# A change to a kernel

A Trainium2 kernel in raw Bass. Each change is traced through the code before it is run; then its result is given, and at the end why.

## The inputs

From the reference program:

~~~python
kernel_name = 'mk_metaformer_d4_conv_nchw96_r4_1760fa'
~~~

The reference program's inputs, by name, type and shape:

~~~text
x: float32 [16, 24, 56, 56]
L0_conv_w_qkv: float32 [24, 288]
L0_conv_pos_emb: float32 [169, 3]
L0_conv_w_out: float32 [96, 24]
L0_conv_b_out: float32 [24]
L0_ffn_W1: float32 [96, 24]
L0_ffn_b1: float32 [96]
L0_ffn_W2: float32 [24, 96]
L0_ffn_b2: float32 [24]
L1_conv_in_proj_w: float32 [96, 24]
L1_conv_conv2d_w: float32 [48, 1, 3, 3]
L1_conv_m_in_proj_w: float32 [96, 48]
L1_conv_m_conv1d_w: float32 [48, 1, 3]
L1_conv_m_conv1d_b: float32 [48]
L1_conv_m_x_proj_w: float32 [35, 48]
L1_conv_m_dt_proj_w: float32 [48, 3]
L1_conv_m_dt_proj_b: float32 [48]
L1_conv_m_A_log: float32 [48, 16]
L1_conv_m_D: float32 [48]
L1_conv_m_out_proj_w: float32 [48, 48]
L1_conv_out_proj_w: float32 [24, 48]
L1_ffn_W1: float32 [96, 24]
L1_ffn_b1: float32 [96]
L1_ffn_W2: float32 [24, 96]
L1_ffn_b2: float32 [24]
L2_conv_xw: float32 [64, 24]
L2_conv_xb: float32 [64]
L2_conv_bcw: float32 [128, 24]
L2_conv_bcb: float32 [128]
L2_conv_dw: float32 [64, 24]
L2_conv_db: float32 [64]
L2_conv_yw: float32 [64, 64]
L2_conv_yb: float32 [64]
L2_conv_mw: float32 [64, 256]
L2_conv_mb: float32 [64]
L2_conv_gw: float32 [64, 256]
L2_conv_gb: float32 [64]
L2_conv_ow: float32 [24, 64]
L2_conv_ob: float32 [24]
L2_ffn_W1: float32 [96, 24]
L2_ffn_b1: float32 [96]
L2_ffn_W2: float32 [24, 96]
L2_ffn_b2: float32 [24]
L3_conv_W_is: float32 [96, 24, 1, 3]
L3_conv_b_is: float32 [96]
L3_conv_W_ss: float32 [96, 24, 3]
L3_conv_b_ss: float32 [96]
L3_ffn_W1: float32 [96, 24]
L3_ffn_b1: float32 [96]
L3_ffn_W2: float32 [24, 96]
L3_ffn_b2: float32 [24]
~~~

## The kernel

This version passes the check below. Parts that the changes do not touch are left out, as marked.

~~~python
from contextlib import ExitStack
import numpy as np
import concourse.bass as bass
from concourse import mybir
F32 = mybir.dt.float32
BF16 = mybir.dt.bfloat16
F16 = mybir.dt.float16
E5M2 = mybir.dt.float8e5
U8 = mybir.dt.uint8
ALU = mybir.AluOpType
ACT = mybir.ActivationFunctionType
AX = mybir.AxisListType
# ... lines 13 to 20 left out
N = ROWS * SIDE
K = PIXELS // N
# ... lines 23 to 27 left out
BANK = 512
# ... lines 29 to 804 left out
def mamba_phase(nc, w, x, normed, mixed):
    with ExitStack() as ctx:
# ... lines 807 to 905 left out
        def done(i):
            return min(max(i, 0), ITEMS)
# ... lines 908 to 929 left out
        with nc.Block() as block:
# ... lines 931 to 1086 left out
            def _(pe):
# ... lines 1088 to 1123 left out
                def out_inner(r, m):
                    pe.wait_ge(yg_in[r % 2], 48 * (r // 2 + 1))
                    pe.wait_ge(silu_z, done(m + 1))
# ... lines 1127 to 1129 left out
                def out_outer(r, m):
                    pe.wait_ge(gated, r + 1)
                    reached(pe, bc_copied, done(m))
# ... lines 1133 to 1147 left out
                for j in range(FIRST, LAST):
                    front, inner, r = item(j + LEAD), item(j + LEAD - 1), by_one(j - LAG)
                    for k in range(6):
                        t = 6 * j + k - 1
                        if k == 3 and inner is not None:
                            reached(pe, taken, done(j - LAG))
# ... lines 1154 to 1161 left out
                        if k == 1 and front is not None:
                            reached(pe, silu_a, front)
                            reached(pe, silu_z, done(front - 1))
                            reached(pe, yi_copied, done(j - LAG))
                            project(front, 0)
                        if k == 2 and front is not None:
                            reached(pe, silu_b, front)
                            reached(pe, relued, done(front - 1))
# ... lines 1170 to 1515 left out
def four_scan_phase(nc, w, x, normed, mixed):
    with ExitStack() as ctx:
# ... lines 1518 to 1528 left out
        rest = buf.sbuf("rest", [P, N])
# ... lines 1530 to 1545 left out
        ps_in = [buf.psum(f"ps_in{i}", [P, BANK]) for i in range(4)]
# ... lines 1547 to 1551 left out
        (projected, sided, multiplied, fronted, turned, scanned, weighed, merged, sigmoided, gated,
         outed, resulted) = (buf.sem(n) for n in (
             "projected", "sided", "multiplied", "fronted", "turned", "scanned", "weighed", "merged",
             "sigmoided", "gated", "outed", "resulted"))
        U, DELTA, B_, C_ = range(4)
        counters = ((projected, 4), (sided, 4), (multiplied, 1), (fronted, 1), (turned, 1),
                    (scanned, DIRS), (weighed, DIRS), (merged, 1), (gated, 1), (outed, 1))
        def done(c, per_chunk=1):
            return (c + 3) * per_chunk
# ... lines 1561 to 1591 left out
        with nc.Block() as block:
            @block.sync
            def _(sp):
# ... lines 1595 to 1606 left out
                def load(f, k):
                    p = k % 2
                    sp.wait_ge(projected, done(f * K + k - 2, 4))
# ... lines 1610 to 1629 left out
            @block.tensor
            def _(pe):
                pe.wait_ge(weights_in, 11 * 16)
                for half in range(2):
                    rows = slice(64 * half, 64 * half + LAT)
                    pe.matmul(ps_in[0][rows, :], yw[:], merge_t.rearrange(
                        "m a d o -> m (a d o)"), start=True, stop=True)
                    for a in range(2):
                        for d in range(DIRS):
                            mm = pe.matmul(ps_in[1 + a][rows, 0:1], merge_t[:, a, d, :], yb[:],
                                           start=(d == 0), stop=(d == DIRS - 1))
                mm.then_inc(folded, 1)
                pe.wait_ge(prepared, 2)
                def tail(c, p):
                    pe.wait_ge(gated, done(c))
                    pe.wait_ge(resulted, c)
                    pe.matmul(ps_out[0:LAT, 0:N], w_out[:], prod[:], start=True, stop=True
                              ).then_inc(outed, 1)
                def slot(f, b, half, k, p, has_tail):
                    if f is not None:
                        c = f * K + k
                        pe.wait_ge(loaded[p], f * (K * 16) + (k // 2 * 32 + 32))
                        for i, read, count in (
                                (DELTA, sided, done(c - 1, 4) - 1), (U, multiplied, done(c - 1)),
                                (C_, sided, done(c - 1, 4)), (B_, fronted, done(c - 1))):
                            pe.wait_ge(read, count)
                            pe.matmul(ps_in[i][:, 0:N], w_in[:, i, :], xin[p][:, :, 1:SIDE + 1],
                                      start=True, stop=True).then_inc(projected, 1)
                    if b is None:
                        return
                    c = b * K + k
                    if has_tail:
                        tail(c - 1, 1 - p)
                    pe.wait_ge(gated, done(c - 1))
                    for n in range(DIRS):
                        pe.wait_ge(weighed, done(c - 1, DIRS) + (n + 1))
                        for rows, ps in zip((IMAGE_0, IMAGE_1), ps_merged):
                            mm = pe.matmul(ps[:, 0:N], w_merge[rows, n, :], products(n, p)[rows, :],
                                           start=(n == 0), stop=(n == DIRS - 1))
                    mm.then_inc(merged, 1)
                stages(pe, slot, tail)
            @block.scalar
            def _(act):
                act.wait_ge(weights_in, 11 * 16)
                act.wait_ge(prepared, 2)
                def open_gate(c, p):
                    act.wait_ge(merged, done(c))
                    act.wait_ge(gated, done(c - 1))
                    act.activation(gate[IMAGE_0], ps_merged[0][IMAGE_1, 0:N], ACT.Sigmoid,
                                   bias=merge_b[IMAGE_1, 1:2]).then_inc(opened, 1)
                    act.activation(gate[IMAGE_1], ps_merged[1][IMAGE_0, 0:N], ACT.Sigmoid,
                                   bias=merge_b[IMAGE_0, 1:2])
                    act.wait_ge(opened, c + 1)
                    act.activation(ps_merged[0][IMAGE_1, 0:N], ps_merged[1][IMAGE_1, 0:N],
                                   ACT.Identity, bias=merge_b[IMAGE_1, 0:1]
                                   ).then_inc(sigmoided, 1)
                def store(c, p):
                    act.wait_ge(outed, done(c))
                    reached(act, left, c * 32)
                    act.activation(result[:], ps_out[0:LAT, 0:N], ACT.Identity,
                                   bias=b_out[:, 0:1]).then_inc(resulted, 1)
                def tail(c, p):
                    open_gate(c, p)
                    store(c, p)
                def turn(c, half, k):
                    act.wait_ge(fronted, done(c))
                    act.activation(turned_rows("drive", half, k),
                                   ring(drive, half)[:, k * N:(k + 1) * N].rearrange(
                                       "p (y x) -> p y x", x=SIDE), ACT.Copy).then_inc(turned, 1)
                def slot(f, b, half, k, p, has_tail):
                    if f is not None and k > 0:
                        turn(f * K + k - 1, half, k - 1)
                    elif b is not None and k == 0:
                        turn(b * K + (K - 1), 1 - half, K - 1)
                    if has_tail:
                        open_gate(b * K + k - 1, 1 - p)
                    if f is not None:
                        c = f * K + k
                        at = slice(k * N, (k + 1) * N)
                        if not isinstance(f, int) or f > 1:
# ... lines 1710 to 1722 stand in the diff
                    if has_tail:
                        store(b * K + k - 1, 1 - p)
                stages(act, slot, tail)
            @block.vector
            def _(dve):
                dve.memset(xin[0][:], 0.0)
                dve.memset(xin[1][:], 0.0)
                for i, (sem, per_chunk) in enumerate(counters):
                    dve.memset(small[:, i:i + 1], 0.0).then_inc(sem, 2 * per_chunk)
                dve.memset(product_b[:], 0.0)
                dve.memset(zero[:], 0.0).then_inc(prepared, 1)
                dve.wait_ge(weights_in, 11 * 16)
                dve.wait_ge(folded, 1)
                dve.wait_ge(prepared, 1)
                for rows, other in ((IMAGE_0, IMAGE_1), (IMAGE_1, IMAGE_0)):
                    both = ps_in[0][rows, :].rearrange("i (a d o) -> i a d o", a=2, d=DIRS)
                    dve.tensor_copy(w_merge[rows, :, rows], both[:, 0])
                    dve.tensor_copy(w_merge[rows, :, other], both[:, 1])
                dve.tensor_tensor(merge_b[:, 0:1], merge_b[:, 0:1], ps_in[1][:, 0:1], ALU.add)
                dve.tensor_tensor(merge_b[:, 1:2], merge_b[:, 1:2], ps_in[2][:, 0:1], ALU.add
                                  ).then_inc(prepared, 1)
                dve.wait_ge(prepared, 2)
                dve.tensor_copy(product_b[IMAGE_0], merge_b[IMAGE_0, 0:1]).then_inc(prepared, 1)
                dve.wait_ge(prepared, 3)
                def tail(c, p):
                    dve.wait_ge(sigmoided, c + 1)
                    dve.wait_ge(outed, done(c - 1))
                    dve.scalar_tensor_tensor(prod[:], ps_merged[0][:, 0:N], product_b[:, 0:1],
                                             gate[:], ALU.add, ALU.mult).then_inc(gated, 1)
                def scan(c, half, k, p, n):
                    d = ORDER[n]
                    a, v = scan_order("decay", half, d, k), scan_order("drive", half, d, k)
                    out, before = h[p][:, n, :], zero[:]
                    if d not in FORWARD:
                        a, v, out = a[:, ::-1], v[:, ::-1], out[:, ::-1]
                    if k > 0:
                        last = N - 1 if d in FORWARD else 0
                        before = h[1 - p][:, n, last:last + 1]
                    dve.tensor_tensor_scan(out, a, v, before, ALU.mult, ALU.add
# ... lines 1762 to 1768 stand in the diff
                def drive_with(f, half, k, p):
                    c = f * K + k
                    dve.wait_ge(multiplied, done(c))
                    dve.wait_ge(projected, done(c, 4))
                    dve.tensor_tensor(ring(drive, half)[:, k * N:(k + 1) * N],
                                      ps_in[B_][:, 0:N], ub[:], ALU.mult
                                      ).then_inc(fronted, 1)
                def slot(f, b, half, k, p, has_tail):
                    if b is not None:
                        c = b * K + k
                        dve.wait_ge(fronted, done(b * K + (K - 1)))
                        dve.wait_ge(scanned, done(c - 1, DIRS))
                        dve.wait_ge(weighed, done(c - 2, DIRS))
                        for n in range(3):
                            if n == 2:
                                dve.wait_ge(turned, done(b * K + (K - 1)))
                            scan(c, 1 - half, k, p, n)
                    if has_tail:
                        tail(b * K + k - 1, 1 - p)
                    if f is not None:
                        share(f, k, p)
                    if b is not None:
                        scan(c, 1 - half, k, p, 3)
                    if f is not None:
                        drive_with(f, half, k, p)
                stages(dve, slot, tail)
            @block.gpsimd
            def _(pool):
                def slot(f, b, half, k, p, has_tail):
                    if b is None:
                        return
                    c = b * K + k
                    pool.wait_ge(merged, done(c - 2))
                    pool.wait_ge(sided, done(b * K + (K - 1), 4))
                    for n, d in enumerate(ORDER):
                        pool.wait_ge(scanned, done(c - 1, DIRS) + (n + 1))
                        if n == 1:
                            pool.wait_ge(merged, done(c - 1))
                        hd, out = h[p][:, n, :], products(n, p)[:, :]
                        if d not in FORWARD:
                            out = out[:, ::-1]
                        if d not in BY_ROW:
                            hd = hd.rearrange("p (x y) -> p x y", y=SIDE)
                            out = out.rearrange("p (x y) -> p x y", y=SIDE)
                        pool.tensor_tensor(out, hd, in_order(cs, 1 - half, d, k), ALU.mult
                                           ).then_inc(weighed, 1)
                stages(pool, slot, lambda c, p: None)
GATES = 4
PAIRED = GATES // 2
HALF_LANES = P // 2
LOADED = ((0, 10), (10, 30), (30, PAD))
def row_lstm_phase(nc, w, x, normed, mixed):
    with ExitStack() as ctx:
        buf = Buffers(nc, ctx, "lstm")
        w_x = buf.sbuf("w_x", [P, 2, PAIRED, P])
        w_h = buf.sbuf("w_h", [P, 3, PAIRED, P])
        biases = buf.sbuf("biases", [P, 2, 2])
        bias = buf.sbuf("bias", [P, 2])
        w_bias = buf.sbuf("w_bias", [P, P])
        ones = buf.sbuf("ones", [P, J * SIDE])
        xs = buf.sbuf("xs", [P, J, PAD, PAD])
        hs = buf.sbuf("hs", [P, J, SIDE + 1, PAD])
        cell = buf.sbuf("cell", [P, J, SIDE])
        new = [buf.sbuf(f"new{p}", [P, J, SIDE]) for p in range(2)]
        opened = [buf.sbuf(f"opened{p}", [P, 2, J, SIDE]) for p in range(2)]
        output = [buf.sbuf(f"output{p}", [P, J, SIDE]) for p in range(2)]
        kept = [buf.sbuf(f"kept{p}", [P, J, SIDE]) for p in range(2)]
        added = [buf.sbuf(f"added{p}", [P, J, SIDE]) for p in range(2)]
        squashed = [buf.sbuf(f"squashed{p}", [P, J, SIDE]) for p in range(2)]
        ps = [buf.psum(f"ps{p}", [P, PAIRED, 2, BANK]) for p in range(2)]
        x_weights_in, h_weights_in, biases_in, prepared, zeroed, stored, stored_last = (
            buf.sem(n) for n in ("x_weights_in", "h_weights_in", "biases_in", "prepared",
                                 "zeroed", "stored",
                                 "stored_last"))
        rows_in = [buf.sem(f"rows_in{part}") for part in range(len(LOADED))]
        summed, opens, tanhed, outputs, kepts, addeds, cells, squasheds, hidden = (
            buf.sem(n) for n in ("summed", "opens", "tanhed", "outputs", "kepts", "addeds",
                                 "cells", "squasheds", "hidden"))
        W = J * SIDE
        FORGET_INPUT, NEW_OUTPUT = 0, 1
        NEW, OUTPUT = 0, 1
        LANES = (slice(0, HALF_LANES), slice(HALF_LANES, P))
        def each_row(eng, row):
            row(0, 0)
            row(1, 1)
            with eng.Fori(1, SIDE // 2) as t:
                row(t * 2, 0)
                row(t * 2 + 1, 1)
        def load_rows(eng, part):
            first, end = LOADED[part]
            at = slice(first * PAD, end * PAD)
            for g in range(G):
                whole = J - (g == G - 1)
                eng.dma_start(
# ... lines 1863 to 1874 left out
        def store_row(eng, g, k, r, done):
            eng.dma_start(by_group[g, k][:, :, r * SIDE:(r + 1) * SIDE],
                          group_rows(hs, g)[:, :, bass.ds(k * ROWS + (r + 1), 1), 1:SIDE + 1
                                            ].rearrange("c j o q -> c j (o q)")
                          ).then_inc(done, 16)
        with nc.Block() as block:
# ... lines 1881 to 1937 left out
            def _(act):
# ... lines 1939 to 1941 left out
                def row(y, p):
                    act.wait_ge(summed, y * PAIRED + 1)
                    reached(act, cells, y)
                    act.activation(opened[p][:].rearrange("c h j q -> c h (j q)"),
                                   ps[p][:, FORGET_INPUT, :, 0:W], ACT.Sigmoid
# ... lines 1947 to 1953 left out
                    for half, lanes in enumerate(LANES):
                        other = LANES[1 - half]
                        op = act.activation(output[p][lanes].rearrange("c j q -> c (j q)"),
                                            ps[p][other, NEW_OUTPUT, half, 0:W], ACT.Sigmoid,
# ... lines 1958 to 2020 left out
    w.update(ff_w1=ff_w1, ff_w2=ff_w2, ff_b1=ff_b1, ff_b2=ff_b2)
# ... lines 2022 to 2143 left out
~~~

## The check

Each version is built for the chip and then run in the instruction-level simulator with its race detector on. The run must end, and the outputs must be finite and agree with the reference within bounds. A version can fail by a data race, a semaphore race, a deadlock, NaN or inf, wrong values, a read of memory that it has not written, or a refusal by the build. The simulator fills memory that was never written with NaN and refuses most reads of bytes that still belong to an earlier tile.

## Change 1, to the kernel above

~~~diff
--- before.py
+++ after.py
@@ -1710,13 +1710,13 @@
                             act.wait_ge(weighed, done((f - 1) * K - 1, DIRS))
                         act.wait_ge(multiplied, done(c - 1))
                         act.wait_ge(projected, done(c - 1, 4) + 1)
+                        act.activation(rest[:], ps_in[DELTA][:, 0:N], ACT.Sigmoid
+                                       ).then_inc(sided, 1)
                         act.activation(ring(decay, half)[:, at], ps_in[DELTA][:, 0:N],
                                        ACT.Sigmoid, scale=-1.0).then_inc(sided, 1)
                         act.activation(turned_rows("decay", half, k),
                                        ps_in[DELTA][:, 0:N].rearrange("p (y x) -> p y x", x=SIDE),
                                        ACT.Sigmoid, scale=-1.0).then_inc(sided, 1)
-                        act.activation(rest[:], ps_in[DELTA][:, 0:N], ACT.Sigmoid
-                                       ).then_inc(sided, 1)
                         act.wait_ge(projected, done(c - 1, 4) + 3)
                         act.activation(ring(cs, half)[:, at], ps_in[C_][:, 0:N], ACT.Copy
                                        ).then_inc(sided, 1)
@@ -1762,7 +1762,7 @@
                                            ).then_inc(scanned, 1)
                 def share(f, k, p):
                     c = f * K + k
-                    dve.wait_ge(sided, done(c - 1, 4) + 3)
+                    dve.wait_ge(sided, done(c - 1, 4) + 1)
                     dve.wait_ge(projected, done(c - 1, 4) + 2)
                     dve.tensor_tensor(ub[:], ps_in[U][:, 0:N], rest[:], ALU.mult
                                       ).then_inc(multiplied, 1)
~~~

### Trace

1. Hunks, in order.
 - Hunk 1, ScalarE slot: the Sigmoid of `ps_in[DELTA]` into `rest` moves ahead of the two `scale=-1.0` Sigmoids into `ring(decay, half)` and `turned_rows("decay", ...)`. Each still adds 1 to `sided`.
 - Hunk 2, VectorE `share`: the wait on `sided` drops from `done(c - 1, 4) + 3` to `done(c - 1, 4) + 1`. It touches `rest`, `ub`, `ps_in[U]`.

2. Counts. `done(c, per)` is (c+3)*per, and `sided` starts at 2*4 = 8 from the memset loop.
 - Chunk 0: rest makes 9, ring decay 10, turned decay 11, cs 12. `share` waits 8+1 = 9.
 - Chunk 1: rest makes 13, and the wait is 13.
 - Last chunk of item f, c = f*K+K-1: rest makes (c+2)*4+1, exactly the wait.
 The total per chunk stays 4, so no wait becomes unreachable.

3. Is `rest` ready when `share` reads it? The increment that brings `sided` to the awaited value is attached to the activation that writes `rest`. Overwriting `rest` in the next chunk follows `act.wait_ge(multiplied, done(c - 1))`, which still precedes the moved line. Both directions hold.

4. Can PE overwrite `ps_in[DELTA]` too early? PE waits `done(c - 1, 4) - 1` before the DELTA matmul: for c = 1 that is 11, after all three Sigmoids in either order. The C_ matmul waits 12, after the cs copy. The moved activation also stays behind `projected, done(c - 1, 4) + 1`, so its source has landed.

5. What else did the old +3 give VectorE? Formerly +1 was ring decay, +2 turned decay, +3 rest, so passing `share` proved that both decay copies of chunk c were written. The scans read `scan_order("decay", half, d, k)` and have no `sided` wait of their own. With +1, `share` of chunk c proves everything of chunk c-1 but only `rest` of chunk c. Within an item, chunks 0..K-2 are therefore proved by the next `share`; chunk K-1 is not.

6. Which waits stand before the scans of that item, at k = 0 with c = b*K?
 - `fronted, done(b * K + (K - 1))`: incremented by VectorE's own `drive_with`, which waits `multiplied` (VectorE's own) and `projected, done(c, 4)`. That fourth projection is PE's B_ matmul, whose preceding waits reach `sided` only to `done(c - 1, 4)`, the previous chunk.
 - `scanned`: VectorE's own.
 - `weighed, done(c - 2, DIRS)`: Pool work on the previous item, whose `sided` wait names that earlier item.
 - `tail` waits on `sigmoided` in slot K-1, but ScalarE's `open_gate` is issued before that slot's Sigmoids, and so says nothing of them.
 None proves the second increment of chunk K-1.

7. Does the `turned` wait cover it? `turn` for chunk K-1 is issued on ScalarE in the following slot, after those Sigmoids on a strict FIFO queue. VectorE waits for it only `if n == 2`. Scans n = 0 and n = 1 go before it. For n = 2 and 3 it offers some cover of the turned decay, through ScalarE's queue order.

8. Do scans 0 or 1 touch chunk K-1 of `ring(decay)`? `ORDER`, `FORWARD` and `scan_order` are left out. The printed lines still say much: the turned drive is awaited only from n = 2, so the first two scans use the row-order ring. With four directions, these should be the forward and backward row scans. A backward scan reverses its operands with `[:, ::-1]` and takes `before` from column 0 of the previous chunk, so its k = 0 must be the end of the image, chunk K-1. That is why even k = 0 waits for `fronted` of chunk K-1, the drive partner of this decay.

9. Follow it for item 0. ScalarE in slot K-1 writes `rest`, incrementing `sided`; VectorE is released, multiplies, drives, increments `fronted`, then starts item 0's row scans. ScalarE's write to `ring(decay, half)[:, at]` for chunk K-1 may still be in flight. The write and the backward scan's read share bytes and no semaphore chain joins them. In time the write would often finish first, since it comes right after `rest`, but that is luck rather than order, and a race detector sees the missing edge.

10. Remaining: Pool still waits for full `sided, done(b * K + (K - 1), 4)` before reading cs. The decay overwrite guard on `weighed` precedes the first Sigmoid. No operand or shape changed, so the build has nothing new to refuse.

11. Weighing: the unordered decay write and read recurs for every item, first at item 0's k = 0 scans. Stale values would need an unlucky schedule, while the missing ordering is present on every one. The forecast is a data race, with the unseen `scan_order` as the remaining doubt.

Verdict before the run: it fails with a data race (chance of passing: 7 in 100).

### Result

The version failed with a data race.

~~~text
RaceCondition: Single-core race (core 0)
READ(scan_decay) without proper synchronization with prior op WRITE(scan_decay) which is Activation instruction #2947, but this READ is only synchronized with Activation instructions through #2946.
Prior Instruction I-22785 : ACT Activation out=[dt.float32@scan_decay_set+2744:[[6272, 128], [1, 392]]] in=[dt.float32@scan_ps_in1_set:[[512, 128], [1, 392]], 0, -1, 0] func=ActivationFunctionType.Sigmoid  update:S[scan_sided]++1
Current Instruction I-23601 : DVE TensorScalarPtr out=[dt.float32@scan_h0_set+783:[[1568, 128], [-1, 392]]] in=[dt.float32@scan_decay_set+3135:[[6272, 128], [-1, 392]], dt.float32@scan_zero_set:[[1, 128], [1, 1]], dt.float32@scan_drive_set+3135:[[6272, 128], [-1, 392]]] op0=AluOpType.mult reverse0=False op1=AluOpType.add reverse1=False apply_transpose=False is_tensor_scalar_addr=False is_scalar_tensor_tensor=True is_tensor_tensor_scan=True negate_second_output=False  update:S[scan_scanned]++1
~~~

## Trying a fix

Step 9 found this. The write #2947 at `scan_decay_set+2744` is chunk 7 of `ring(decay, half)`; the read from +3135 into `scan_h0_set+783` is scan n = 1 at k = 0. VectorE needs `sided` for both decay copies before scanning, while `share` may keep +1.

~~~diff
--- before.py
+++ after.py
@@ -1778,4 +1778,5 @@
                         c = b * K + k
                         dve.wait_ge(fronted, done(b * K + (K - 1)))
+                        dve.wait_ge(sided, done(b * K + (K - 1) - 1, 4) + 3)
                         dve.wait_ge(scanned, done(c - 1, DIRS))
                         dve.wait_ge(weighed, done(c - 2, DIRS))
~~~

For item 0 and K = 8 the wait asks for 39: 36 after chunk 6, then rest, ring decay and turned decay of chunk 7. ScalarE issues those in its preceding slot, without needing these scans, so no cycle arises. Later `sided` increments follow the counted ones on the same queue. The remaining risk is a second dependency, in left-out lines, that the old +3 also covered; that seems small. Chance of passing: 93 in 100.

The patched version passed the check.

The patched version passed, so the missing order is supplied and the fault cured; it was not run on a chip. "VectorE needs `sided` for both decay copies before scanning" asks too much for scans 0 and 1: the ring copy, +2, is enough for them, and the `turned` wait at n = 2 covers the turned copy, because `turn` of chunk K-1 follows it on ScalarE's queue. The message shows the ring only for scan 1; for scan 0 this rests on the left-out `scan_order`. Awaiting +3 gives up a possible overlap of the turned decay write with these two scans. `share` keeps +1, so the change stays whole. The printed lines show no other place to mend.

## Why change 1 failed

The rule comes from the code and the message: a wait proves to its engine the increments it counts and whatever is ordered before them. Before the change `rest` was the third increment and `share` waited for +3, so passing it proved both decay copies. With +1 it proves only `rest` of its own chunk, and no other wait before scan n = 1 at k = 0 proves the ring decay of chunk K-1, which that scan reads.

The Trainium skill's page "Trainium Architecture — The Big Picture" calls unsynchronised access by independent engines a real hazard, but `share`, `drive_with` and scan 0 run on VectorE before the read, so wrong data on a chip is unclear (not run).

The trace in hindsight. The forecast was right, and by the right cause. Steps 5 and 6 decided it and hold. Step 8 rested on the left-out `ORDER` and `scan_order`; the message settles it for scan 1, a reversed scan that reads the last chunk at k = 0. Step 7 left the cover for n = 2 and 3 through ScalarE's queue as partial; the third increment, which the patched version awaits, proves the turned decay as well. Step 9's choice of item 0 is not confirmed, since the message does not name the item.

To carry over. When increments of one counter are reordered or a wait on it is lowered, list everything the old count proved to that engine, including reads in later stages with no wait of their own, and check the last chunk, which no later wait covers before its first readers run.
